# A change to a kernel

A Trainium2 kernel in raw Bass. Each change is traced through the code before it is run; then its result is given, and at the end why.

## The inputs

The reference program's inputs, by name, type and shape:

~~~text
L0_attn_hidden_states: float32 [8, 256, 128]
L0_attn_in_proj_w: float32 [512, 128]
L0_attn_conv_w: float32 [256, 32, 4]
L0_attn_conv_b: float32 [256]
L0_attn_ln_g: float32 [256]
L0_attn_ln_b: float32 [256]
L0_attn_fc_w: float32 [128, 256]
L0_attn_fc_b: float32 [128]
L0_attn_cproj_w: float32 [256, 128]
L0_attn_cproj_b: float32 [256]
L0_attn_out_w: float32 [128, 256]
L0_ffn_gate_w: float32 [8, 128]
L0_ffn_w1: float32 [8, 128, 352]
L0_ffn_w2: float32 [8, 352, 128]
L0_ffn_w3: float32 [8, 128, 352]
L1_attn_Wqkv: float32 [128, 384]
L1_attn_bqkv: float32 [384]
L1_attn_Wout: float32 [128, 128]
L1_attn_bout: float32 [128]
L1_attn_omega: float32 [8, 32]
L1_ffn_w1_w: float32 [512, 128]
L1_ffn_w1_s: float32 [512]
L1_ffn_w2_w: float32 [512, 128]
L1_ffn_w2_s: float32 [512]
L1_ffn_h1_w: float32 [512, 512]
L1_ffn_h1_s: float32 [512]
L1_ffn_h2_w: float32 [512, 512]
L1_ffn_h2_s: float32 [512]
L1_ffn_w3_w: float32 [128, 512]
L1_ffn_w3_s: float32 [128]
~~~

## The kernel

This version passes the check below. Parts that the changes do not touch are left out, as marked.

~~~python
import numpy as np
import concourse.bass as bass
from concourse import mybir
from contextlib import ExitStack
P = 128
BATCHES, SEQ, D = 8, 256, 128
TOKENS = BATCHES * SEQ
TILES = SEQ // P
INNER, TAPS, GROUPS = 256, 4, 8
PAD = TAPS - 1
EXPERTS, TOP_K, HIDDEN = 8, 2, 352
HIDDEN_TILES = -(-HIDDEN // P)
# ... lines 13 to 15 left out
WIDE = D + 2
AT_SCORE, AT_DEST = D, D + 1
ANSWERS = TOKENS * TOP_K + (EXPERTS + DUMMY_TILES) * P
RING, GOT_RING = 8, 6
REGION = TOKENS + P
ROWS = EXPERTS * REGION + DUMMY_TILES * P
HEADS, FEATS = 16, 32
HEAD_DIM = D // HEADS
GROUP_HEADS = P // FEATS
HEAD_GROUPS = HEADS // GROUP_HEADS
FF = 512
FF_TILES = FF // P
ATTENTION_LAG, MLP_LAG = 6, 3
# ... lines 29 to 34 stand in the diff
C_UPTO = C_BASE + EXPERTS
C_TILE = C_UPTO + EXPERTS * EXPERTS
C_ROW = C_TILE + SLOT_TILES
MEMSETS = 5
C_FIRST = C_ROW + SLOT_TILES
C_DEST = C_FIRST + P
C_SPLIT = C_DEST + BATCHES * TILES * TOP_K
C_ALL = C_SPLIT + 3
def steps(engine, count, lag, step, ahead=0, first=0, left=0):
    for i in range(first, lag + 1):
        step(i)
    with engine.Fori(lag + 1, count - ahead) as i:
        step(i)
    for i in range(count - ahead, count + lag - left):
        step(i)
# ... lines 50 to 54 left out
        steps(engine, BATCHES, ATTENTION_LAG, attention_step, left=3)
    last = BATCHES + ATTENTION_LAG - 1
# ... lines 57 to 64 left out
def live(n, count):
    return not isinstance(n, int) or 0 <= n < count
def wait(engine, semaphore, value):
    if not isinstance(value, int) or value > 0:
        engine.wait_ge(semaphore, value)
def build(nc, A, out):
    fp32, f32r, bf16 = mybir.dt.float32, mybir.dt.float32r, mybir.dt.bfloat16
    u32, i32 = mybir.dt.uint32, mybir.dt.int32
    ALU, ACT, AX = mybir.AluOpType, mybir.ActivationFunctionType, mybir.AxisListType
    ctx = ExitStack()
    with ctx:
        def sb(name, shape, dt=fp32):
            return ctx.enter_context(nc.sbuf_tensor("sb_" + name, shape, dt))
        def sems(prefix, names):
            return {n: ctx.enter_context(nc.semaphore(f"{prefix}_{n}")) for n in names.split()}
        routed = nc.dram_tensor("routed", [ROWS, WIDE], fp32).ap()
        answers = nc.dram_tensor("answers", [ANSWERS, D], fp32).ap()
        const = sb("const", [P, C_ALL])
        ident = const[:, C_IDENT:C_IDENT + P]
        first_row = const[:, C_FIRST:C_FIRST + P]
        rows_of = sb("rows_of", [P, BATCHES, TILES * TOP_K, WIDE])
        rows_by_k = rows_of[:, :, :, :].rearrange("p b (t k) c -> p b t k c", k=TOP_K)
        x_in = sb("x_in", [P, BATCHES, TILES * D])
        xT_in = sb("xT_in", [P, BATCHES, PAD + SEQ])
# ... lines 89 to 97 left out
        out_wT = sb("out_wT", [P, 2, D])
        gate_wT = sb("gate_wT", [P, EXPERTS])
# ... lines 100 to 114 left out
        before = sb("before", [P, P], bf16)
        ones_bf = sb("ones_bf", [P, P], bf16)
        ones = sb("ones", [P, FEATS])
        minus_half = sb("minus_half", [P, TILES])
        eps = sb("eps", [P, TILES])
        front_hi = sb("front_hi", [P, TAPS + 1, INNER], f32r)
        front_lo = sb("front_lo", [P, TAPS + 1, INNER], f32r)
        fc_g = sb("fc_g", [P, 2, D])
        conv_b3 = sb("conv_b3", [P, INNER], bf16)
        fc_bias = sb("fc_bias", [P, 1])
# ... lines 125 to 127 left out
        w13_hi = sb("w13_hi", [P, EXPERTS, 2 * HIDDEN], f32r)
        w13_lo = sb("w13_lo", [P, EXPERTS, 2 * HIDDEN], f32r)
        qk_hi, qk_lo = sb("qk_hi", [P, 4, P], f32r), sb("qk_lo", [P, 4, P], f32r)
# ... lines 131 to 141 stand in the diff
        stats = sb("stats", [P, TILES, 6])
        mv = sb("mv", [P, TILES, 2])
        veps = sb("veps", [P, TILES])
        rstd = sb("rstd", [P, TILES])
        stats_h = sb("stats_h", [P, TILES, 6])
        mv_h = sb("mv_h", [P, TILES, 2])
# ... lines 148 to 167 stand in the diff
        n_tiles_s = sb("n_tiles_s", [P, EXPERTS], i32)
        n_tiles = sb("n_tiles", [P, EXPERTS])
        upto_p = sb("upto_p", [P, EXPERTS, EXPERTS])
# ... lines 171 to 180 left out
        starts = [sum(rooms[:n]) for n in range(len(rooms) + 1)]
        stage = sb("stage", [P, max(EXPERTS * 2 * HIDDEN, starts[-1])])
        w13 = stage[:, 0:EXPERTS * 2 * HIDDEN].rearrange("p (e c) -> p e c", e=EXPERTS)
        hid_room, hidT_room, act1_room, rows_in, rows_out, f_res, ff_out = (stage[:, a:b] for a, b in zip(starts, starts[1:]))
        rows_in = rows_in.rearrange("p (j d) -> p j d", d=WIDE)
        rows_out, ff_out = (r.rearrange("p (j d) -> p j d", d=D) for r in (rows_out, ff_out))
        rT_hi, rT_lo = sb("rT_hi", [P, FLY, P], f32r), sb("rT_lo", [P, FLY, P], f32r)
        hid, hidT = (r.rearrange("p (j f) -> p j f", j=FLY) for r in (hid_room, hidT_room))
# ... lines 189 to 201 stand in the diff
        def over(parts, first, n, k):
            return parts[:, :, :].rearrange("p e c -> p (e c)")[:, first:first + n * k].rearrange("p (n k) -> p n k", k=k)
        x3T_hi, x3T_lo = (over(w, 0, BATCHES, SEQ) for w in (w13_hi, w13_lo))
        a_hi, a_lo = (over(w, TOKENS, FF_TILES, SEQ) for w in (w13_hi, w13_lo))
        g_hi, g_lo = (over(w, TOKENS + FF_TILES * SEQ, FF_TILES, SEQ) for w in (w13_hi, w13_lo))
        st_hi, st_lo = (over(w, TOKENS + 2 * FF_TILES * SEQ, 4, SEQ) for w in (w13_hi, w13_lo))
        fi_hi, fi_lo = (over(w, 0, 2, FF) for w in (front_hi, front_lo))
        f_silu = work[:, 0, :].rearrange("p (m t) -> p m t", t=SEQ)
        f_a, f_g = room(x_in)[:, :, 0:SEQ], room(x_in)[:, :, SEQ:]
        f_last = room(xT_in)[:, :, 0:SEQ]
# ... lines 212 to 215 left out
        ps = ctx.enter_context(nc.psum_tensor("ps", [P, 8, 512], fp32))
        in_bank = (1, 2, 3, 1)
        def half_bank(bank, m):
            return ps[:, bank + m % 2, m // 2 * SEQ:(m // 2 + 1) * SEQ]
# ... lines 220 to 227 stand in the diff
        mo_out = [ctx.enter_context(nc.semaphore(f"mo_stored{j}")) for j in range(FLY)]
        mo_in = [ctx.enter_context(nc.semaphore(f"mo_loaded{j}")) for j in range(FLY)]
        at_got = [ctx.enter_context(nc.semaphore(f"at_got{j}")) for j in range(GOT_RING)]
        at = sems("at", "sum1 res mv rstd x2 kept tr x2T lo qk st st_hi st_lo v_mm v_tok v_use"
                  " kf kp qf qp kv_mm kv kv_tr kvT nd den rden att out"
                  " res3 mv3 rstd3 x3 kept3 tr3 x3_hi x3_lo")
        ff = sems("ff", "in_mm silu act a_hi a_lo g1 g_hi g_lo g2 h1_mm h2_mm out_mm res mv rstd out stored")
        block = ctx.enter_context(nc.Block())
        def loaded(engine, table, first, count, most):
            return nc.values_load_multi_w_load_instructions(table[0:1, bass.ds(first, count)], engines=(engine,),
                                                            min_val=0, max_val=most, skip_runtime_bounds_check_because="the table is built within these bounds")[1]
        @block.sync
        def _(sp):
            for tile, src in ((w_h, "w_h"), (conv_bd, "conv_bd")):
                sp.dma_start(tile[:, :, :], A[src]).then_inc(ld["front"], 16)
            sp.dma_start(xT_in[:, 0, :], A["xT"][:, 0, :]).then_inc(ld["x_first"], 16)
# ... lines 244 to 247 left out
            for half, sem in enumerate((ld["w13_a"], ld["w13_b"])):
                part = slice(half * EXPERTS // 2, (half + 1) * EXPERTS // 2)
                sp.dma_start(w13[:, part, :], A["w13"][:, part, :]).then_inc(sem, 16)
# ... lines 251 to 297 left out
        def _(pool):
# ... lines 299 to 303 left out
            def inverse_root(sem_mv, sem, n, mv_, veps_, rstd_, tiles):
                pool.wait_ge(sem_mv, 2 * n)
                nc.gpsimd.tensor_tensor(veps_[:, 0:tiles], mv_[:, 0:tiles, 1], eps[:, 0:tiles], ALU.add).then_inc(sem, 1)
                pool.wait_ge(sem, 2 * n - 1)
                for t in range(0, tiles, TILES):
                    last = nc.gpsimd.tensor_tensor(rstd_[:, t:t + TILES], veps_[:, t:t + TILES], minus_half[:, :], ALU.pow)
                last.then_inc(sem, 1)
            pool.wait_ge(wt["memset"], MEMSETS)
            pool.wait_ge(ld["conv"], 16 * 8)
            pool.wait_ge(ld["const"], 16)
            less = [const[:, C_SPLIT + n:C_SPLIT + n + 1] for n in range(3)]
            nc.gpsimd.tensor_copy(conv_b3[:, :], conv_b[:, :]).then_inc(wt["conv_b3"], 1)
            for n in range(2):
                pool.wait_ge(wt["conv_b3"], 3 * n + 1)
                nc.gpsimd.tensor_scalar(b_part, conv_b3[:, :], less[n], None, ALU.mult).then_inc(wt["conv_b3"], 1)
                pool.wait_ge(wt["conv_b3"], 3 * n + 2)
                nc.gpsimd.tensor_tensor(b_rest, b_rest if n else conv_b[:, :], b_part, ALU.subtract).then_inc(wt["conv_b3"], 1)
                pool.wait_ge(wt["conv_b3"], 3 * n + 3)
                if n == 0:
                    nc.gpsimd.tensor_copy(conv_b3[:, :], b_rest).then_inc(wt["conv_b3"], 1)
                else:
                    nc.gpsimd.tensor_scalar(conv_b3[:, :], b_rest, less[2], None, ALU.mult).then_inc(wt["conv_b3"], 1)
            pool.wait_ge(ld["const"], 16)
# ... lines 327 to 366 stand in the diff
            pool.memset(hid[:, :, :], 0.0).then_inc(wt["hid_zero"], 1)
            def split_qk(i):
                if i == 0:
                    pool.wait_ge(ld["att"], 16 * 7)
                    nc.gpsimd.tensor_copy(qk_hi[:, :, :], qk_w[:, :, :]).then_inc(wt["att_hi"], 1)
                else:
                    pool.wait_ge(wt["att_hi"], 1)
                    nc.gpsimd.tensor_tensor(qk_lo[:, :, :], qk_w[:, :, :], qk_hi[:, :, :].bitcast(fp32), ALU.subtract).then_inc(wt["att_lo"], 1)
            def split_omega(i):
                if i == 0:
                    nc.gpsimd.tensor_copy(om_hi[:, :], omega[:, :]).then_inc(wt["att_hi"], 1)
                else:
                    pool.wait_ge(wt["att_hi"], 2)
                    nc.gpsimd.tensor_tensor(om_lo[:, :], omega[:, :], om_hi[:, :].bitcast(fp32), ALU.subtract).then_inc(wt["att_lo"], 1)
            def split_ff(r, i):
                whole = ff_h[r // FF_TILES][:, r % FF_TILES, :]
# ... lines 383 to 432 left out
            def mlp_rest(i):
# ... lines 434 to 436 left out
                if live(i, BATCHES):
                    for m in range(FF_TILES):
                        pool.wait_ge(ff["a_hi"], FF_TILES * i + m + 1)
                        nc.gpsimd.tensor_tensor(a_lo[:, m, :], f_a[:, m, :], a_hi[:, m, :].bitcast(fp32), ALU.subtract).then_inc(ff["a_lo"], 1)
# ... lines 441 to 443 left out
        def _(act):
            act.dma_start(w_gate[:, :], A["w_gate"]).then_inc(ld["front"], 16)
            act.dma_start(const[:, :], A["const"]).then_inc(ld["const"], 16)
            for tile, src in ((conv_b, "conv_b"), (ln_gb, "ln_gb"), (fc_b, "fc_b"),
                              (cproj_b, "cproj_b"), (gate_wT, "gate_wT")):
                act.dma_start(tile[:, :], A[src]).then_inc(ld["conv"], 16)
            act.wait_ge(ld["front"], 16 * 3)
            nc.scalar.activation(front_hi[:, TAPS, :], w_gate[:, :], ACT.Copy).then_inc(wt["front_hi"], 1)
            for t in range(2):
                act.wait_ge(wt["conv_mm"], t + 1)
# ... lines 454 to 503 stand in the diff
                act.dma_start(routed[bass.ds(end, P), :], A["pad"][e * P:(e + 1) * P, :]).then_inc(wt["zero_rows"], 16)
            def expert_step(i):
                for j in range(FLY):
                    t = FLY * i + j
                    if live(i, SLOT_TILES // FLY):
                        act.wait_ge(mo["tr"], t + 1)
                        wait(act, mo["up"], t - FLY + 1)
                        nc.scalar.activation(rT_hi[:, j, :], ps[:, 0, 0:P], ACT.Copy).then_inc(mo["hi"], 1)
# ... lines 512 to 618 left out
        def _(dve):
# ... lines 620 to 626 left out
            def row_sums(src, stats_, tiles, width, sem):
                for t in range(tiles):
                    last = V.bn_stats(stats_[:, t, :], src[:, t * width:(t + 1) * width])
                last.then_inc(sem, 1)
            def row_moments(stats_, mv_, tiles, sem, n):
                dve.wait_ge(sem, 2 * n - 1)
                alone(dve, carrier["dve"])
                for t in range(tiles):
                    last = V.bn_aggr(mv_[:, t, :], stats_[:, t, :])
                last.then_inc(sem, 1)
            def moments(src, stats_, mv_, tiles, width, sem, n):
                row_sums(src, stats_, tiles, width, sem)
                row_moments(stats_, mv_, tiles, sem, n)
            def normalise(dst, src, mv_, rstd_, tiles, width, sem):
                for t in range(tiles):
                    cols = slice(t * width, (t + 1) * width)
                    last = V.tensor_scalar(dst[:, cols], src[:, cols], mv_[:, t, 0:1], rstd_[:, t:t + 1],
                                           ALU.subtract, ALU.mult)
                last.then_inc(sem, 1)
# ... lines 646 to 651 stand in the diff
                dve.wait_ge(wt["front_hi"], t + 2)
                V.tensor_tensor(front_lo[:, 0:TAPS, t * P:(t + 1) * P], ps[:, t, :].rearrange("p (k o) -> p k o", o=P),
                                front_hi[:, 0:TAPS, t * P:(t + 1) * P].bitcast(fp32), ALU.subtract).then_inc(wt["front_lo"], 1)
            def small_weights():
                dve.wait_ge(wt["small_mm"], 4)
                V.scalar_tensor_tensor(fc_g[:, :, :], ps[:, 3, 0:D].unsqueeze(1).to_broadcast([P, 2, D]), -1.0 / INNER, fc_g[:, :, :],
                                       ALU.mult, ALU.add).then_inc(wt["fc_g"], 1)
                V.tensor_copy(mid_out[:, :], ps[:, 4, 0:D]).then_inc(wt["small"], 1)
                V.tensor_tensor(fc_bias[:, :], ps[:, 6, 0:1], fc_b[:, :], ALU.add).then_inc(wt["small"], 1)
                V.tensor_copy(out_bias[:, :], ps[:, 5, 0:D]).then_inc(wt["small"], 1)
            iota = const[:, C_IOTA:C_IOTA + EXPERTS]
            base = const[:, C_BASE:C_BASE + EXPERTS]
            logits = ps[:, 6, SEQ:SEQ + TILES * EXPERTS].rearrange("p (t e) -> p t e", e=EXPERTS)
            rank_ps = ps[:, 7, 32:32 + TILES * EXPERTS].rearrange("p (t e) -> p t e", e=EXPERTS)
            def best(b):
                dve.wait_ge(g0["logits"], b + 1)
# ... lines 668 to 788 stand in the diff
            V.tensor_scalar(n_tiles_f[:, :], ps[:, 7, 64:64 + EXPERTS], float(P - 1), None, ALU.add).then_inc(tb["step"], 1)
            dve.wait_ge(tb["step"], 1)
            V.tensor_copy(n_tiles_i[:, :], n_tiles_f[:, :]).then_inc(tb["step"], 1)
# ... lines 792 to 796 left out
            V.tensor_tensor(upto_p[:, :, :], const[:, C_UPTO:C_UPTO + EXPERTS * EXPERTS].rearrange("p (a b) -> p a b", b=EXPERTS),
                            n_tiles[:, :].unsqueeze(1).to_broadcast([P, EXPERTS, EXPERTS]), ALU.mult).then_inc(tb["step"], 1)
            V.tensor_scalar(skip_rows[:, :], n_tiles[:, :], -float(P), float(REGION), ALU.mult, ALU.add).then_inc(tb["step"], 1)
            dve.wait_ge(tb["step"], 5)
            V.reduce_sum(upto[:, :], upto_p[:, :, :], axis=AX.X).then_inc(tb["step"], 1)
# ... lines 802 to 870 left out
                    V.tensor_tensor(by_tile(res[:, :]), sum1[:, :, :], x_kept[:, b, :, :], ALU.add).then_inc(at["res"], 1)
# ... lines 872 to 942 left out
                    V.tensor_tensor(by_tile(f_res), by_tile(ps[:, 0, 0:TILES * D]), x_kept[:, b, :, :], ALU.add).then_inc(ff["res"], 1)
# ... lines 944 to 967 left out
        def _(pe):
            mm, transpose = nc.tensor.matmul, nc.tensor.transpose
# ... lines 970 to 978 left out
            def small_weights():
                pe.wait_ge(ld["conv"], 16 * 8)
                for t in range(2):
                    last = mm(ps[:, 4, 0:D], cproj[:, t, :], out_wT[:, t, :], start=t == 0, stop=t == 1)
                last.then_inc(wt["small_mm"], 1)
                for t in range(2):
                    last = mm(ps[:, 6, 0:1], fc_wT[:, t, :], ln_gb[:, 2 + t:3 + t], start=t == 0, stop=t == 1)
                last.then_inc(wt["small_mm"], 1)
                pe.wait_ge(wt["cproj_bb"], 2)
                for t in range(2):
                    last = mm(ps[:, 5, 0:D], cproj_bb[:, t, :], out_wT[:, t, :], start=t == 0, stop=t == 1)
                last.then_inc(wt["small_mm"], 1)
                pe.wait_ge(wt["memset"], MEMSETS)
                pe.wait_ge(wt["fc_g"], 2)
                for t in range(2):
                    last = mm(ps[:, 3, 0:D], ones_all, fc_g[:, t, :], start=t == 0, stop=t == 1)
                last.then_inc(wt["small_mm"], 1)
            def front(b):
                pe.wait_ge(g0["x_lo"], b + 1)
                wait(pe, g0["gate"], b)
                wait(pe, g0["h"], b)
                if b == 0:
                    pe.wait_ge(wt["conv_b3"], 7)
# ... lines 1002 to 1008 stand in the diff
                        mm3(ps[:, t, 0:INNER], x_at(tap), (front_hi[:, tap, :], front_lo[:, tap, :]), False, False)
                    last = mm(ps[:, t, 0:INNER], ones_bf[:, :], conv_b3[:, :], start=False, stop=True)
                last.then_inc(g0["front"], 1)
            def transposes(b):
                pe.wait_ge(g0["h"], b + 1)
                wait(pe, g0["hT"], b)
                for t in range(TILES):
                    for k in range(2):
                        cols = slice((2 * t + k) * P, (2 * t + k + 1) * P)
                        last = transpose(ps[:, 2, cols], h[:, t, k * P:(k + 1) * P], ident)
                last.then_inc(g0["tr"], 1)
            def pre_transposes(b):
                pe.wait_ge(g0["pre"], b + 1)
                wait(pe, g0["mid"], b)
                for t in range(TILES):
                    last = transpose(ps[:, 3, t * P:(t + 1) * P], pre[:, t * D:(t + 1) * D], ident)
                last.then_inc(g0["pre_tr"], 1)
            def output(b):
                pe.wait_ge(g0["mid"], b + 1)
                pe.wait_ge(g0["hT"], b + 1)
                wait(pe, g0["res"], b)
                for t in range(TILES):
# ... lines 1031 to 1084 stand in the diff
            pe.wait_ge(tb["ready"], 1)
            pe.wait_ge(wt["moe_lo"], EXPERTS)
            pe.wait_ge(ld["w2"], 16)
# ... lines 1088 to 1090 left out
            def expert_step(i):
                for j in range(FLY):
# ... lines 1093 to 1104 left out
                    if live(u, SLOT_TILES):
# ... lines 1106 to 1108 left out
                        for w in range(2):
                            cols = slice(w * HIDDEN, (w + 1) * HIDDEN)
# ... lines 1111 to 1136 left out
            def attention_step(i, meanwhile=None):
                b = i - 4
                if live(b, BATCHES):
                    pe.wait_ge(at["st_lo"], 2 * b + 1)
                    wait(pe, at["qp"], b)
                    for t in range(TILES):
                        cols = slice(t * P, (t + 1) * P)
# ... lines 1144 to 1165 left out
                if live(b, BATCHES):
                    pe.wait_ge(at["st_lo"], 2 * b + 2)
                    pe.wait_ge(at["kp"], b + 1)
                    for g in range(HEAD_GROUPS):
                        cols = slice((g % 2) * P, (g % 2 + 1) * P)
# ... lines 1171 to 1220 left out
                if live(b, BATCHES):
                    pe.wait_ge(at["att"], b + 1)
                    for t in range(TILES):
                        dst = ps[:, 7, t * D:(t + 1) * D]
# ... lines 1225 to 1241 left out
            def square_layer(layer, b, tiles, bank, x_hi, x_lo, ready, read, done, exact):
# ... lines 1243 to 1245 left out
                for m in tiles:
                    rows = slice(m * P, (m + 1) * P)
                    wait(pe, read, FF_TILES * b + (m - 1 if m >= 2 else 0))
                    for k in range(FF_TILES):
                        row = layer * FF_TILES + k
# ... lines 1251 to 1299 left out
def layouts(a):
    f = np.float32
    tiled = lambda w: np.ascontiguousarray(w.reshape(-1, P, w.shape[-1]).transpose(1, 0, 2))
    cols = lambda v: np.ascontiguousarray(v.reshape(-1, P).T)
# ... lines 1304 to 1325 left out
    A["out_wT"] = tiled(np.ascontiguousarray(a["L0_attn_out_w"].T))
# ... lines 1327 to 1383 left out
~~~

## The check

Each version is built for the chip and then run in the instruction-level simulator with its race detector on. The run must end, and the outputs must be finite and agree with the reference within bounds. A version can fail by a data race, a semaphore race, a deadlock, NaN or inf, wrong values, a read of memory that it has not written, or a refusal by the build. The simulator fills memory that was never written with NaN and refuses most reads of bytes that still belong to an earlier tile.

## Change 1, to the kernel above

~~~diff
--- before.py
+++ after.py
@@ -29,6 +29,7 @@
 EARLY = 2
 FLY = 3
 EPS = 1e-5
+EXPERTS_AT = {1: (0, 1, 2), 2: (3, 4, 5), 3: (6, 7)}
 C_IDENT, C_BEFORE, C_KVMASK = 0, P, 2 * P
 C_IOTA = 3 * P
 C_BASE = C_IOTA + EXPERTS
@@ -131,11 +132,13 @@
         om_hi, om_lo = sb("om_hi", [P, 2 * P], f32r), sb("om_lo", [P, 2 * P], f32r)
         fh_hi, fh_lo = sb("fh_hi", [P, 2 * FF_TILES, FF], f32r), sb("fh_lo", [P, 2 * FF_TILES, FF], f32r)
         ff_out_w = sb("ff_out_w", [P, FF_TILES, D])
-        xT_hi, xT_lo = sb("xT_hi", [P, PAD + SEQ], f32r), sb("xT_lo", [P, PAD + SEQ], f32r)
+        xT_hi, xT_lo = sb("xT_hi", [P, 2, PAD + SEQ], f32r), sb("xT_lo", [P, 2, PAD + SEQ], f32r)
+        touched = sb("touched", [P, 1])
+        base_row = sb("base_row", [P, TILES, EXPERTS], bf16)
         work = sb("work", [P, 4, TILES * INNER])
         gate, h = (work[:, n, :].rearrange("p (t f) -> p t f", f=INNER) for n in range(2))
         pre, b_rest, ones_all, b_part = work[:, 2, 0:SEQ], work[:, 2, SEQ:], work[:, 3, 0:P], work[:, 3, SEQ:]
-        hT = sb("hT", [P, TILES, 2 * P])
+        hT = sb("hT", [P, 2, TILES, 2 * P])
         mid = sb("mid", [P, SEQ])
         res = sb("res", [P, TILES * D])
         x1T = sb("x1T", [P, SEQ])
@@ -148,20 +151,16 @@
         veps_h = sb("veps_h", [P, TILES])
         rstd_hs = sb("rstd_hs", [P, 2, TILES])
         rstd_h = rstd_hs[:, 0, :]
-        kv_room = sb("kv_room", [P, 2, SEQ])
         top = sb("top", [P, TILES, EXPERTS])
         top_at = sb("top_at", [P, TILES, EXPERTS], u32)
         below = sb("below", [P, TILES, EXPERTS])
         exps = sb("exps", [P, TILES, EXPERTS])
         denom = sb("denom", [P, TILES])
         rdenom = sb("rdenom", [P, TILES])
-        chosen_at = sb("chosen_at", [P, TILES, TOP_K])
         chosen = sb("chosen", [P, TILES * TOP_K, EXPERTS])
         either = sb("either", [P, TILES, EXPERTS], bf16)
         earlier = sb("earlier", [P, TILES, EXPERTS], bf16)
-        rank = sb("rank", [P, TILES, EXPERTS])
         rank_of = sb("rank_of", [P, TILES * TOP_K, EXPERTS])
-        row_f = sb("row_f", [P, TILES * TOP_K])
         row = sb("row", [P, BATCHES, TILES * TOP_K], u32)
         n_tiles_f = sb("n_tiles_f", [P, EXPERTS])
         n_tiles_i = sb("n_tiles_i", [P, EXPERTS], i32)
@@ -189,13 +188,13 @@
         act1 = act1_room[:, 0:FLY * HIDDEN].rearrange("p (j f) -> p j f", j=FLY)
         got = w2[:, :, :, :].rearrange("p e h d -> p (e h d)").rearrange("p (n t k d) -> p n t k d", t=TILES, k=TOP_K, d=D)
         x_kept = rows_by_k[:, :, :, 0, 0:D]
-        kv, kvT = (kv_room[:, n, :].rearrange("p (a f) -> p a f", f=P) for n in range(2))
+        kv, kvT = (hT[:, 0, n, :].rearrange("p (a f) -> p a f", f=P) for n in range(2))
         sum1, v_tok = (work[:, n, 0:SEQ].rearrange("p (t d) -> p t d", d=D) for n in range(2))
         v_use = mid[:, :].rearrange("p (t d) -> p t d", d=D)
         x2, x2T = work[:, 0, SEQ:], work[:, 1, SEQ:]
         den, rden = work[:, 2, 0:SEQ], work[:, 2, SEQ:]
         att, x3 = work[:, 3, 0:SEQ], work[:, 3, SEQ:]
-        x2T_hi, x2T_lo = xT_hi[:, 0:SEQ], xT_lo[:, 0:SEQ]
+        x2T_hi, x2T_lo = xT_hi[:, 0, 0:SEQ], xT_lo[:, 0, 0:SEQ]
         st = hid_room[:, 0:4 * SEQ].rearrange("p (s t) -> p s t", t=SEQ)
         kp = hidT_room[:, 0:TILES * HEADS * FEATS].rearrange("p (t f) -> p t f", t=TILES)
         qp = act1_room[:, 0:HEAD_GROUPS * SEQ].rearrange("p (g t) -> p g t", t=SEQ)
@@ -220,8 +219,8 @@
         ld = sems("ld", "const front x_first x conv w13_a w13_b w2 att ff")
         wt = sems("wt", "before memset dest hid_zero conv_mm front_hi front_lo fc_g conv_b3 cproj_bb small_mm small x_bias zero_rows moe_hi moe_lo att_hi att_lo ff_hi ff_lo fi_hi fi_lo ff_out odd_any odd_mm odd_i")
         g0 = sems("g0", "x_hi x_lo front gate h mv rstd pre tr pre_tr hT fc mid out res"
-                  " mv1 rstd1 x1 kept x1_tr x1T logits choose top_at below exps weigh score"
-                  " rank_mm added rank place row carry sent")
+                  " mv1 rstd1 x1 kept x1_tr x1T logits found top_at below marked both exps weigh score"
+                  " rank_mm added place row carry sent")
         carrier = sems("carrier", "dve pool")
         tb = sems("tb", "count ends step ready")
         mo = sems("mo", "tr hi lo up act1 hid hid_tr hidT down out")
@@ -327,40 +326,41 @@
             nc.gpsimd.tensor_copy(rows_of[:, :, :, AT_DEST].bitcast(u32),
                                   const[:, C_DEST:C_SPLIT].bitcast(u32).rearrange("p (b r) -> p b r", b=BATCHES)).then_inc(wt["dest"], 1)
             pool.wait_ge(wt["dest"], 1)
+            def low_part_of_expert(e):
+                pool.wait_ge(wt["moe_hi"], e + 1)
+                nc.gpsimd.tensor_tensor(w13_lo[:, e, :], w13[:, e, :], w13_hi[:, e, :].bitcast(fp32),
+                                        ALU.subtract).then_inc(wt["moe_lo"], 1)
+            def scatter(b, some):
+                for r in some:
+                    nc.gpsimd.indirect_dma_start(
+                        routed[:, :], bass.IndirectOffsetOnAxis(ap=row[:, b, r:r + 1], axis=0),
+                        rows_of[:, b, r, :], None).then_inc(g0["sent"], 16)
             def route_step(i):
                 b = i - 4
-                if live(b, BATCHES):
+                if live(i, BATCHES):
+                    wait(pool, g0["pre"], i - 1)
+                    inverse_root(g0["mv"], g0["rstd"], i + 1, mv_h, veps_h, rstd_hs[:, i % 2, :], TILES)
+                first = 1 if live(i - 2, BATCHES) else TILES * TOP_K
+                if live(b, BATCHES):
+                    if i >= BATCHES and live(i - 2, BATCHES):
+                        inverse_root(g0["mv1"], g0["rstd1"], i - 1, mv, veps, rstd, TILES)
                     pool.wait_ge(g0["kept"], b + 1)
                     pool.wait_ge(g0["score"], b + 1)
                     pool.wait_ge(g0["row"], b + 1)
                     alone(pool, carrier["pool"])
-                def scatter(b, r):
-                    nc.gpsimd.indirect_dma_start(
-                        routed[:, :], bass.IndirectOffsetOnAxis(ap=row[:, b, r:r + 1], axis=0),
-                        rows_of[:, b, r, :], None).then_inc(g0["sent"], 16)
-                early = TOP_K if i >= BATCHES else 4
-                if live(b, BATCHES):
-                    for r in range(early):
-                        scatter(b, r)
-                if live(i - 2, BATCHES):
+                    scatter(b, range(first))
+                if live(i - 2, BATCHES) and i < BATCHES:
                     inverse_root(g0["mv1"], g0["rstd1"], i - 1, mv, veps, rstd, TILES)
                 if live(b, BATCHES):
-                    for r in range(early, TILES * TOP_K):
-                        scatter(b, r)
-                if live(i, BATCHES):
-                    wait(pool, g0["pre"], i - 1)
-                    inverse_root(g0["mv"], g0["rstd"], i + 1, mv_h, veps_h, rstd_hs[:, i % 2, :], TILES)
+                    scatter(b, range(first, TILES * TOP_K))
                 if i == 0:
                     pool.wait_ge(ld["x"], 32)
                     pool.wait_ge(wt["small"], 3)
                     x_tiles = x_in[:, :, :].rearrange("p b (t d) -> p (b t) d", d=D)
                     nc.gpsimd.tensor_tensor(x_tiles, x_tiles, out_bias[:, :].unsqueeze(1).to_broadcast([P, BATCHES * TILES, D]),
                                             ALU.add).then_inc(wt["x_bias"], 1)
-                e = i - 1
-                if live(e, EXPERTS):
-                    pool.wait_ge(wt["moe_hi"], e + 1)
-                    nc.gpsimd.tensor_tensor(w13_lo[:, e, :], w13[:, e, :], w13_hi[:, e, :].bitcast(fp32),
-                                            ALU.subtract).then_inc(wt["moe_lo"], 1)
+                for e in EXPERTS_AT.get(i, ()):
+                    low_part_of_expert(e)
             for i in range(BATCHES + 4):
                 route_step(i)
             pool.wait_ge(wt["moe_lo"], EXPERTS)
@@ -454,50 +454,50 @@
                 nc.scalar.activation(front_hi[:, 0:TAPS, t * P:(t + 1) * P],
                                      ps[:, t, :].rearrange("p (k o) -> p k o", o=P), ACT.Copy).then_inc(wt["front_hi"], 1)
             def high_part(b):
-                if isinstance(b, int) and b <= 1:
+                if b <= 1:
                     act.wait_ge(ld["x"] if b else ld["x_first"], 16 * (b + 1))
-                wait(act, g0["front"], b)
-                nc.scalar.activation(xT_hi[:, :], xT_in[:, b, :], ACT.Copy).then_inc(g0["x_hi"], 1)
+                wait(act, g0["front"], b - 1)
+                nc.scalar.activation(xT_hi[:, b % 2, :], xT_in[:, b, :], ACT.Copy).then_inc(g0["x_hi"], 1)
             def gate_of(b):
+                nc.scalar.activation(touched[:, :], ones[:, 0:1], ACT.Silu)
                 act.wait_ge(g0["front"], b + 1)
                 wait(act, g0["h"], b)
                 nc.scalar.activation(gate[:, :, :], ps[:, 0:2, INNER:], ACT.Silu).then_inc(g0["gate"], 1)
             high_part(0)
-            gate_of(0)
             high_part(1)
+            act.wait_ge(wt["memset"], MEMSETS)
             def conv_step(i):
-                b = i - 2
-                if live(b, BATCHES):
-                    act.wait_ge(g0["pre_tr"], b + 1)
-                    act.wait_ge(wt["small"], 2)
-                    nc.scalar.activation(mid[:, :], ps[:, 3, 0:SEQ], ACT.Silu, bias=fc_bias[:, 0:1]).then_inc(g0["mid"], 1)
-                b = i - 1
-                if live(b, BATCHES):
-                    act.wait_ge(g0["tr"], b + 1)
-                    wait(act, g0["out"], b)
-                    nc.scalar.activation(hT[:, :, :].rearrange("p t f -> p (t f)"), ps[:, 2, :], ACT.Copy).then_inc(g0["hT"], 1)
-                b = i - 3
-                if live(b, BATCHES):
-                    act.wait_ge(g0["below"], b + 1)
-                    nc.scalar.activation(exps[:, :, :], below[:, :, :], ACT.Exp).then_inc(g0["exps"], 1)
-                if live(i + 1, BATCHES):
-                    gate_of(i + 1)
+                if live(i, BATCHES):
+                    gate_of(i)
                 if live(i + 2, BATCHES):
                     high_part(i + 2)
-                b = i - 2
+                b = i - 3
                 if live(b, BATCHES):
                     act.wait_ge(g0["x1_tr"], b + 1)
                     wait(act, g0["logits"], b)
                     nc.scalar.activation(x1T[:, :], ps[:, 6, 0:SEQ], ACT.Copy).then_inc(g0["x1T"], 1)
-                b = i - 2
-                if live(b, BATCHES):
                     act.wait_ge(g0["x1"], b + 1)
                     nc.scalar.activation(rows_by_k[:, b, :, 1, 0:D], rows_by_k[:, b, :, 0, 0:D], ACT.Copy).then_inc(g0["kept"], 1)
+                b = i - 1
+                if live(b, BATCHES):
+                    act.wait_ge(g0["pre_tr"], b + 1)
+                    act.wait_ge(wt["small"], 2)
+                    wait(act, g0["out"], b)
+                    nc.scalar.activation(mid[:, :], ps[:, 3, 0:SEQ], ACT.Silu, bias=fc_bias[:, 0:1]).then_inc(g0["mid"], 1)
                 if live(i, BATCHES):
-                    first = isinstance(i, int) and i < EXPERTS // 2
-                    act.wait_ge(ld["w13_a"] if first else ld["w13_b"], 16)
-                    nc.scalar.activation(w13_hi[:, i, :], w13[:, i, :], ACT.Copy).then_inc(wt["moe_hi"], 1)
-            steps(act, BATCHES, 3, conv_step, ahead=2)
+                    act.wait_ge(g0["tr"], i + 1)
+                    wait(act, g0["out"], i - 1)
+                    nc.scalar.activation(hT[:, i % 2, :, :].rearrange("p t f -> p (t f)"), ps[:, 2, :], ACT.Copy).then_inc(g0["hT"], 1)
+                b = i - 3
+                if live(b, BATCHES):
+                    act.wait_ge(g0["below"], b + 1)
+                    wait(act, g0["score"], b)
+                    nc.scalar.activation(exps[:, :, :], below[:, :, :], ACT.Exp).then_inc(g0["exps"], 1)
+                for e in EXPERTS_AT.get(i, ()):
+                    act.wait_ge(ld["w13_a"] if e < EXPERTS // 2 else ld["w13_b"], 16)
+                    nc.scalar.activation(w13_hi[:, e, :], w13[:, e, :], ACT.Copy).then_inc(wt["moe_hi"], 1)
+            for i in range(BATCHES + 3):
+                conv_step(i)
             act.wait_ge(tb["ends"], 1)
             for e in range(1, EXPERTS, 2):
                 end = act.value_load(ends[0:1, e:e + 1], min_val=0, max_val=EXPERTS * REGION)
@@ -646,6 +646,8 @@
             V.memset(earlier[:, :, :], 0.0).then_inc(wt["before"], 1)
             dve.wait_ge(ld["const"], 16)
             V.tensor_copy(before[:, :], const[:, C_BEFORE:C_BEFORE + P]).then_inc(wt["before"], 1)
+            V.tensor_scalar(base_row[:, :, :], const[:, C_BASE:C_BASE + EXPERTS].unsqueeze(1).to_broadcast([P, TILES, EXPERTS]),
+                            ident[:, 0:1], None, ALU.mult).then_inc(wt["before"], 1)
             dve.wait_ge(wt["front_hi"], 1)
             V.tensor_tensor(front_lo[:, TAPS, :], w_gate[:, :], front_hi[:, TAPS, :].bitcast(fp32), ALU.subtract).then_inc(wt["front_lo"], 1)
             for t in range(2):
@@ -668,121 +670,118 @@
                 alone(dve, carrier["dve"])
                 for t in range(TILES):
                     last = V.max(top[:, t, :], logits[:, t, :])
-                last.then_inc(g0["choose"], 1)
+                last.then_inc(g0["found"], 1)
             def best_at(b):
-                dve.wait_ge(g0["choose"], 4 * b + 1)
+                dve.wait_ge(g0["found"], b + 1)
                 alone(dve, carrier["dve"])
                 for t in range(TILES):
                     last = V.max_index(top_at[:, t, :], top[:, t, :], logits[:, t, :])
                 last.then_inc(g0["top_at"], 1)
+                wait(dve, g0["exps"], b)
                 V.tensor_tensor(below[:, :, :], top[:, :, :], top[:, :, 0:1].to_broadcast([P, TILES, EXPERTS]),
                                 ALU.subtract).then_inc(g0["below"], 1)
-            def best_numbers(b):
+            by_choice = chosen[:, :, :].rearrange("p (t k) e -> p t k e", k=TOP_K)
+            def mark(b):
                 dve.wait_ge(g0["top_at"], b + 1)
-                V.tensor_copy(chosen_at[:, :, :], top_at[:, :, 0:TOP_K]).then_inc(g0["choose"], 1)
-            def mark(b):
-                dve.wait_ge(g0["choose"], 4 * b + 2)
-                V.tensor_tensor(chosen[:, :, :].rearrange("p (t k) e -> p t k e", k=TOP_K),
-                                iota.unsqueeze(1).unsqueeze(1).to_broadcast([P, TILES, TOP_K, EXPERTS]),
-                                chosen_at[:, :, :].unsqueeze(3).to_broadcast([P, TILES, TOP_K, EXPERTS]),
-                                ALU.is_equal).then_inc(g0["choose"], 1)
+                V.tensor_tensor(by_choice, iota.unsqueeze(1).unsqueeze(1).to_broadcast([P, TILES, TOP_K, EXPERTS]),
+                                top_at[:, :, 0:TOP_K].unsqueeze(3).to_broadcast([P, TILES, TOP_K, EXPERTS]),
+                                ALU.is_equal).then_inc(g0["marked"], 1)
             def mark_both(b):
-                dve.wait_ge(g0["choose"], 4 * b + 3)
+                dve.wait_ge(g0["marked"], b + 1)
                 wait(dve, g0["rank_mm"], b)
-                of_tile = chosen[:, :, :].rearrange("p (t k) e -> p t k e", k=TOP_K)
-                V.tensor_tensor(either[:, :, :], of_tile[:, :, 0, :], of_tile[:, :, 1, :], ALU.add).then_inc(g0["choose"], 1)
+                V.tensor_tensor(either[:, :, :], by_choice[:, :, 0, :], by_choice[:, :, 1, :], ALU.add).then_inc(g0["both"], 1)
             def add_first(b):
-                dve.wait_ge(g0["choose"], 4 * b + 4)
+                dve.wait_ge(g0["both"], b + 1)
+                wait(dve, g0["carry"], b)
                 V.tensor_tensor(earlier[:, 1, :], earlier[:, 0, :], either[:, 0, :], ALU.add).then_inc(g0["added"], 1)
             def weigh_and_place(b):
-                dve.wait_ge(g0["rank_mm"], b + 1)
-                V.tensor_tensor(rank[:, :, :], rank_ps, base.unsqueeze(1).to_broadcast([P, TILES, EXPERTS]),
-                                ALU.add).then_inc(g0["rank"], 1)
                 dve.wait_ge(g0["exps"], b + 1)
                 V.reduce_sum(denom[:, :], exps[:, :, :], axis=AX.X).then_inc(g0["weigh"], 1)
-                dve.wait_ge(g0["rank"], b + 1)
-                V.tensor_tensor(rank_of[:, :, :].rearrange("p (t k) e -> p t k e", k=TOP_K),
-                                chosen[:, :, :].rearrange("p (t k) e -> p t k e", k=TOP_K),
-                                rank[:, :, :].unsqueeze(2).to_broadcast([P, TILES, TOP_K, EXPERTS]),
+                dve.wait_ge(g0["rank_mm"], b + 1)
+                V.tensor_tensor(rank_of[:, :, :].rearrange("p (t k) e -> p t k e", k=TOP_K), by_choice,
+                                rank_ps.unsqueeze(2).to_broadcast([P, TILES, TOP_K, EXPERTS]),
                                 ALU.mult).then_inc(g0["place"], 1)
                 dve.wait_ge(g0["weigh"], 2 * b + 1)
                 V.reciprocal(rdenom[:, :], denom[:, :]).then_inc(g0["weigh"], 1)
-                dve.wait_ge(g0["place"], 2 * b + 1)
-                V.reduce_sum(row_f[:, :], rank_of[:, :, :], axis=AX.X).then_inc(g0["place"], 1)
+                V.tensor_tensor(earlier[:, 0, :], earlier[:, 1, :], either[:, 1, :], ALU.add).then_inc(g0["carry"], 1)
+                dve.wait_ge(g0["place"], b + 1)
+                with nc.allow_low_precision(reason="one term of the sum is a whole number, the rest are zero"):
+                    V.reduce_sum(row[:, b, :], rank_of[:, :, :], axis=AX.X).then_inc(g0["row"], 1)
                 dve.wait_ge(g0["weigh"], 2 * b + 2)
                 V.tensor_tensor(rows_by_k[:, b, :, :, AT_SCORE], exps[:, :, 0:TOP_K],
                                 rdenom[:, :].unsqueeze(2).to_broadcast([P, TILES, TOP_K]), ALU.mult).then_inc(g0["score"], 1)
-                V.tensor_tensor(earlier[:, 0, :], earlier[:, 1, :], either[:, 1, :], ALU.add).then_inc(g0["carry"], 1)
-                dve.wait_ge(g0["place"], 2 * b + 2)
-                V.tensor_copy(row[:, b, :], row_f[:, :]).then_inc(g0["row"], 1)
             h_flat = h[:, :, :].rearrange("p t f -> p (t f)")
             def low_part(b):
                 dve.wait_ge(g0["x_hi"], b + 1)
-                V.tensor_tensor(xT_lo[:, :], xT_in[:, b, :], xT_hi[:, :].bitcast(fp32), ALU.subtract).then_inc(g0["x_lo"], 1)
+                wait(dve, g0["front"], b - 1)
+                V.tensor_tensor(xT_lo[:, b % 2, :], xT_in[:, b, :], xT_hi[:, b % 2, :].bitcast(fp32), ALU.subtract).then_inc(g0["x_lo"], 1)
             low_part(0)
             dve.wait_ge(ld["conv"], 16 * 8)
             for t in range(2):
                 V.tensor_copy(cproj_bb[:, t, :], cproj_b[:, t:t + 1].to_broadcast([P, P])).then_inc(wt["cproj_bb"], 1)
                 V.tensor_scalar(fc_g[:, t, :], fc_wT[:, t, :], ln_gb[:, t:t + 1], None, ALU.mult).then_inc(wt["fc_g"], 1)
+            def gated(b):
+                dve.wait_ge(g0["gate"], b + 1)
+                wait(dve, g0["tr"], b)
+                V.tensor_tensor(h[:, :, :], ps[:, 0:2, 0:INNER], gate[:, :, :], ALU.mult).then_inc(g0["h"], 1)
+            def scaled_product(b):
+                dve.wait_ge(g0["fc"], b + 1)
+                dve.wait_ge(g0["rstd"], 2 * (b + 1))
+                wait(dve, g0["pre_tr"], b)
+                if b == 0:
+                    dve.wait_ge(wt["conv_b3"], 7)
+                for t in range(TILES):
+                    cols = slice(t * D, (t + 1) * D)
+                    last = V.tensor_scalar(pre[:, cols], ps[:, 4, cols], rstd_hs[:, b % 2, t:t + 1], None, ALU.mult)
+                last.then_inc(g0["pre"], 1)
+            def residual(b):
+                dve.wait_ge(g0["out"], b + 1)
+                wait(dve, g0["x1"], b)
+                if b == 0:
+                    dve.wait_ge(wt["x_bias"], 1)
+                V.tensor_tensor(res[:, :], ps[:, 5, 0:SEQ], x_in[:, b, :], ALU.add).then_inc(g0["res"], 1)
+                dve.wait_ge(g0["res"], b + 1)
+                row_sums(res, stats, TILES, D, g0["mv1"])
+            def first_norm(b):
+                dve.wait_ge(g0["rstd1"], 2 * (b + 1))
+                for t in range(TILES):
+                    last = V.tensor_scalar(x_kept[:, b, t, :], res[:, t * D:(t + 1) * D], mv[:, t, 0:1], rstd[:, t:t + 1],
+                                           ALU.subtract, ALU.mult)
+                last.then_inc(g0["x1"], 1)
             def conv_step(i):
-                chosen_now, summed = live(i - 3, BATCHES), live(i - 2, BATCHES)
-                if summed:
-                    b = i - 2
-                    dve.wait_ge(g0["fc"], b + 1)
-                    dve.wait_ge(g0["rstd"], 2 * (b + 1))
-                    wait(dve, g0["pre_tr"], b)
-                    if b == 0:
-                        dve.wait_ge(wt["conv_b3"], 7)
-                    for t in range(TILES):
-                        cols = slice(t * D, (t + 1) * D)
-                        last = V.tensor_scalar(pre[:, cols], ps[:, 4, cols], rstd_hs[:, b % 2, t:t + 1], None, ALU.mult)
-                    last.then_inc(g0["pre"], 1)
-                if live(i, BATCHES):
-                    dve.wait_ge(g0["gate"], i + 1)
-                    wait(dve, g0["tr"], i)
-                    V.tensor_tensor(h[:, :, :], ps[:, 0:2, 0:INNER], gate[:, :, :], ALU.mult).then_inc(g0["h"], 1)
                 if live(i + 1, BATCHES):
                     low_part(i + 1)
-                if chosen_now:
-                    best(i - 3)
-                if summed:
-                    dve.wait_ge(g0["out"], i - 1)
-                    wait(dve, g0["x1"], i - 2)
-                    if isinstance(i, int) and i == 2:
-                        dve.wait_ge(wt["x_bias"], 1)
-                    V.tensor_tensor(res[:, :], ps[:, 5, 0:SEQ], x_in[:, i - 2, :], ALU.add).then_inc(g0["res"], 1)
-                if chosen_now:
-                    best_at(i - 3)
-                if summed:
-                    dve.wait_ge(g0["res"], i - 1)
-                    row_sums(res, stats, TILES, D, g0["mv1"])
-                if chosen_now:
-                    best_numbers(i - 3)
-                if chosen_now:
-                    mark(i - 3)
-                if summed:
-                    row_moments(stats, mv, TILES, g0["mv1"], i - 1)
-                if chosen_now:
-                    mark_both(i - 3)
+                if live(i, BATCHES):
+                    gated(i)
+                if i == 0:
+                    small_weights()
+                if live(i - 1, BATCHES):
+                    scaled_product(i - 1)
                 if live(i, BATCHES):
                     dve.wait_ge(g0["h"], i + 1)
                     row_sums(h_flat, stats_h, TILES, INNER, g0["mv"])
-                if chosen_now:
-                    add_first(i - 3)
+                if live(i - 4, BATCHES) and i <= BATCHES:
+                    weigh_and_place(i - 4)
                 if live(i, BATCHES):
                     wait(dve, g0["rstd"], 2 * i)
                     row_moments(stats_h, mv_h, TILES, g0["mv"], i + 1)
-                if summed:
-                    dve.wait_ge(g0["rstd1"], 2 * (i - 1))
-                    for t in range(TILES):
-                        last = V.tensor_scalar(x_kept[:, i - 2, t, :], res[:, t * D:(t + 1) * D], mv[:, t, 0:1], rstd[:, t:t + 1],
-                                               ALU.subtract, ALU.mult)
-                    last.then_inc(g0["x1"], 1)
-                if isinstance(i, int) and i == 0:
-                    small_weights()
-                if chosen_now:
-                    weigh_and_place(i - 3)
-            for i in range(BATCHES + 3):
+                if live(i - 2, BATCHES):
+                    residual(i - 2)
+                if live(i - 3, BATCHES):
+                    best(i - 3)
+                if live(i - 2, BATCHES):
+                    row_moments(stats, mv, TILES, g0["mv1"], i - 1)
+                if live(i - 3, BATCHES):
+                    best_at(i - 3)
+                if live(i - 4, BATCHES) and i > BATCHES:
+                    weigh_and_place(i - 4)
+                if live(i - 3, BATCHES):
+                    mark(i - 3)
+                    mark_both(i - 3)
+                    add_first(i - 3)
+                if live(i - 2, BATCHES):
+                    first_norm(i - 2)
+            for i in range(BATCHES + 4):
                 conv_step(i)
             dve.wait_ge(tb["count"], 1)
             V.tensor_tensor(ends[:, :], ps[:, 7, 64:64 + EXPERTS], base, ALU.add).then_inc(tb["ends"], 1)
@@ -1002,7 +1001,7 @@
                 for t in range(TILES):
                     def x_at(tap):
                         cols = slice(t * P + tap, t * P + tap + P)
-                        return xT_hi[:, cols], xT_lo[:, cols]
+                        return xT_hi[:, b % 2, cols], xT_lo[:, b % 2, cols]
                     both = [w[:, PAD:, :].rearrange("p k o -> p (k o)") for w in (front_hi, front_lo)]
                     mm3(ps[:, t, :], x_at(PAD), both, True, False)
                     for tap in range(PAD):
@@ -1031,54 +1030,52 @@
                     dst = ps[:, 5, t * D:(t + 1) * D]
                     mm(dst, mid[:, t * P:(t + 1) * P], mid_out[:, :], start=True, stop=False)
                     for k in range(2):
-                        last = mm(dst, hT[:, t, k * P:(k + 1) * P], out_wT[:, k, :], start=False, stop=k == 1)
+                        last = mm(dst, hT[:, b % 2, t, k * P:(k + 1) * P], out_wT[:, k, :], start=False, stop=k == 1)
                 last.then_inc(g0["out"], 1)
-            front(0)
-            small_weights()
+            def rank_of_rows(b):
+                pe.wait_ge(g0["added"], b + 1)
+                wait(pe, g0["place"], b)
+                dst = ps[:, 7, 32:32 + TILES * EXPERTS]
+                mm(dst, ones_bf[:, :], base_row[:, :, :].rearrange("p t e -> p (t e)"), start=True, stop=False)
+                mm(dst, before[:, :], either[:, :, :].rearrange("p t e -> p (t e)"), start=False, stop=False)
+                mm(dst, ones_bf[:, :], earlier[:, :, :].rearrange("p t e -> p (t e)"), start=False, stop=True)\
+                    .then_inc(g0["rank_mm"], 1)
+            def x1_transposes(b):
+                pe.wait_ge(g0["x1"], b + 1)
+                wait(pe, g0["x1T"], b)
+                wait(pe, g0["top_at"], b)
+                for t in range(TILES):
+                    last = transpose(ps[:, 6, t * P:(t + 1) * P], x_kept[:, b, t, :], ident)
+                last.then_inc(g0["x1_tr"], 1)
+            def projection(b):
+                pe.wait_ge(g0["hT"], b + 1)
+                wait(pe, g0["pre"], b)
+                for t in range(TILES):
+                    for k in range(2):
+                        last = mm(ps[:, 4, t * D:(t + 1) * D], hT[:, b % 2, t, k * P:(k + 1) * P], fc_g[:, k, :], start=k == 0, stop=k == 1)
+                last.then_inc(g0["fc"], 1)
+            def gate_logits(b):
+                pe.wait_ge(g0["x1T"], b + 1)
+                for t in range(TILES):
+                    last = mm(ps[:, 6, SEQ + t * EXPERTS:SEQ + (t + 1) * EXPERTS], x1T[:, t * P:(t + 1) * P], gate_wT[:, :],
+                              start=True, stop=True)
+                last.then_inc(g0["logits"], 1)
             def conv_step(i):
-                if isinstance(i, int) and i == 1:
+                if live(i, BATCHES):
+                    front(i)
+                if i == 0:
+                    small_weights()
                     pe.wait_ge(ld["const"], 16)
-                    pe.wait_ge(wt["before"], 2)
-                    pe.wait_ge(wt["memset"], MEMSETS)
+                if i == 1:
+                    pe.wait_ge(wt["before"], 3)
                     pe.wait_ge(wt["small"], 3)
                     pe.wait_ge(wt["fc_g"], 3)
-                for stage, b in ((pre_transposes, i - 2), (transposes, i - 1), (output, i - 2)):
-                    if live(b, BATCHES):
-                        stage(b)
-                if live(i + 1, BATCHES):
-                    front(i + 1)
-                b = i - 3
-                if live(b, BATCHES):
-                    pe.wait_ge(g0["added"], b + 1)
-                    wait(pe, g0["rank"], b)
-                    dst = ps[:, 7, 32:32 + TILES * EXPERTS]
-                    mm(dst, before[:, :], either[:, :, :].rearrange("p t e -> p (t e)"), start=True, stop=False)
-                    mm(dst, ones_bf[:, :], earlier[:, :, :].rearrange("p t e -> p (t e)"), start=False, stop=True)\
-                        .then_inc(g0["rank_mm"], 1)
-                b = i - 2
-                if live(b, BATCHES):
-                    pe.wait_ge(g0["x1"], b + 1)
-                    wait(pe, g0["x1T"], b)
-                    wait(pe, g0["top_at"], b)
-                    for t in range(TILES):
-                        last = transpose(ps[:, 6, t * P:(t + 1) * P], x_kept[:, b, t, :], ident)
-                    last.then_inc(g0["x1_tr"], 1)
-                b = i - 1
-                if live(b, BATCHES):
-                    pe.wait_ge(g0["hT"], b + 1)
-                    wait(pe, g0["pre"], b)
-                    for t in range(TILES):
-                        for k in range(2):
-                            last = mm(ps[:, 4, t * D:(t + 1) * D], hT[:, t, k * P:(k + 1) * P], fc_g[:, k, :], start=k == 0, stop=k == 1)
-                    last.then_inc(g0["fc"], 1)
-                b = i - 2
-                if live(b, BATCHES):
-                    pe.wait_ge(g0["x1T"], b + 1)
-                    for t in range(TILES):
-                        last = mm(ps[:, 6, SEQ + t * EXPERTS:SEQ + (t + 1) * EXPERTS], x1T[:, t * P:(t + 1) * P], gate_wT[:, :],
-                                  start=True, stop=True)
-                    last.then_inc(g0["logits"], 1)
-            for i in range(BATCHES + 3):
+                steady = ((rank_of_rows, 4), (x1_transposes, 3), (projection, 1), (output, 2), (gate_logits, 3), (pre_transposes, 1), (transposes, 0))
+                ending = ((projection, 1), (rank_of_rows, 4), (x1_transposes, 3), (pre_transposes, 1), (output, 2), (gate_logits, 3))
+                for stage, lag in steady if i < BATCHES else ending:
+                    if live(i - lag, BATCHES):
+                        stage(i - lag)
+            for i in range(BATCHES + 4):
                 conv_step(i)
             pe.wait_ge(g0["carry"], BATCHES)
             mm(ps[:, 7, 64:64 + EXPERTS], ones_bf[:, :], earlier[:, 0, :], start=True, stop=True).then_inc(tb["count"], 1)
~~~

### Trace

1. Hunks in order.
- Constants: `EXPERTS_AT` assigns experts 0-2, 3-5, 6-7 to steps 1, 2, 3.
- Buffers: `xT_hi`, `xT_lo`, `hT` get two slots; `touched` and `base_row` (bf16) are new; `kv_room`, `chosen_at`, `rank`, `row_f` go. `kv`, `kvT` move into `hT[:, 0]`, and `x2T_hi/lo` into slot 0.
- Semaphores: `choose` splits into `found`, `marked`, `both`; `rank` goes.
- Pool: inverse roots move ahead, scatters split 1 + 3, expert low parts regrouped.
- ACT: unrolled; dummy Silu into `touched`; new order.
- DVE: `base_row`; `row` (u32) direct from `reduce_sum`; new order, 12 steps.
- PE: slots; base added by matmul in bank 7; `steady` and `ending` orders.

2. Space: `xT` grows 2 x 259 x 4 = 2072 bytes per partition, `hT` 2048; `kv_room` returns 2048. The growth is about 2 KiB and the total cannot be formed from the printed lines.

3. Is the double-buffered `xT` safe? ACT `high_part(2)` writes slot 0 after `wait(act, g0["front"], b - 1)`, front >= 1. Front(0) waited x_lo >= 1, so both readers of slot 0 are finished. DVE `low_part(2)` waits x_hi >= 3 and front >= 1. For b = 7, front >= 6 means front(5), the last user of slot 1. Closed by those waits.

4. `hT`: `hT(2)` waits `out` >= 1. On PE projection(0) is in step 1 and output(0) in step 2; the Trainium skill on TensorE states that matmuls complete in program order, so out = 1 covers both reads. `mid(b)` waits out >= b. `kv` in slot 0: the last conv user is output(6), before the expert phase, and attention follows that. Whether a left-out memset names `kv` is not shown.

5. Does the startup deadlock? Step 0: ACT does high parts 0 and 1, waits memset, then gate_of(0) needs front 1. PE front(0) needs x_lo 1 and conv_b3 7, both free of step 0. DVE: low_part(1), gated(0) after gate 1, then `small_weights` needs small_mm 4. PE issues that right after front(0), needing fc_g 2 and cproj_bb 2, which DVE issued before its loop. PE transposes(0) needs h 1, ACT hT(0) needs tr 1. Pool's first root needs mv 2, which DVE gives at the end of step 0; x_bias needs small 3. No cycle.

6. Step 1: PE front(1) has x_lo 2, gate 1, h 1; then before 3, small 3, fc_g 3 are all issued earlier. Projection(0) has hT 1. DVE gated(1) needs gate 2, from front 2; scaled_product(0) needs fc 1, rstd 2; PE pre_transposes(0) then gets pre 1. ACT mid(0) gets pre_tr 1, hT(1) gets tr 2. Pool needs mv 4, then moe_hi 1 to 3, ACT's last work of step 1. It moves.

7. Steps 2 and 3: residual(0) gets out 1 and x_bias 1; moments bring mv1 to 2; Pool step 2 does rstd 6 then rstd1 2; first_norm(0) makes x1 1. Step 3: PE x1_transposes(0), projection(2), output(1), then gate_logits(0) waits x1T 1, which ACT step 3 gives after gate_of(3) and high_part(5), both satisfied by front 4. DVE best(0) sees logits 1, added reaches 1; ACT exps(0) needs below 1 and runs after hT(3), whose tr 4 needs h 4, DVE's earlier gated(3). No cycle.

8. Step 4, a full one: rank_of_rows(0) needs added 1; DVE weigh(0) comes after row_sums(4) and needs exps 1 and rank_mm 1; moments(4) needs rstd 8. Pool needs mv 10, kept 1, score 1, row 1, then scatters one, does mv1 6, scatters three. DVE's first_norm(2) waits rstd1 6, and residual(2) before it needs out 3. All flow forward.

9. The ending. Step 8: projection(7) hT 8; rank(4) added 5; x1_tr(5) x1 6; pre_tr(7) pre 8, which is DVE's first work of step 8; output(6) mid 7; logits(5) x1T 6. ACT mid(7) needs out 7, after pre_tr on PE. Pool inverse_root 7 needs mv1 14 before its scatter. Step 9: DVE best_at(6) needs exps 6 (ACT step 8); weigh(5) now follows but precedes mark(6), so `chosen` is still batch 5's. ACT exps(6) waits score 6, given by weigh(5). Step 10: rank(6), x1_tr(7), logits(7); ACT's last trip i = 10 gives x1T 8 and exps 8. Step 11: rank(7) and weigh(7), scatter(7). Final carry is 8. Loop lengths agree.

10. PSUM banks. 0/1: front waits gate and h, DVE reads after gate. 2: hT. 3: mid. 4: pre. 5: res. 6: transposes(b) wait x1T >= b and top_at >= b, logits wait x1T >= b + 1, ACT reads after x1_tr, DVE after logits. 7: `wait(pe, g0["place"], b)` covers the single reader `rank_of`. The removed `rank` wait has this replacement. No pair is left unguarded.

11. Same-engine DVE reads: mark waits top_at, mark_both marked, add_first both and carry; the carry add writes `earlier[0]` after rank_mm. `below` waits exps >= b, `exps` waits score >= b, `either` waits rank_mm >= b. first_norm reads mv after rstd1, so the next moments cannot disturb Pool. The `rstd_hs` slot is guarded by pre >= i - 1.

12. `touched`: repeated ACT writes with no own semaphore. Between two of them stands the wait for tr i + 1, which follows h, which follows gate, itself after the earlier touch on a strict FIFO engine. `ones` is read after the memset wait. Nothing reads `touched`.

13. Is bf16 enough for the base? REGION is 2048 + 128 = 2176 = 17 x 128. `ends` is counts plus base with at most EXPERTS * REGION, which suggests base = e x 2176; the largest, 7 x 17 x 128 = 119 x 128, needs 7 bits, exact in bf16. The scalar `ident[:, 0:1]` leaves only partition 0, so the ones matmul adds it once. `start=True` is on this first matmul only. Exact in fp32 PSUM.

14. Are operands legal? `mark` mixes fp32 iota with u32 `top_at`; the skill says integer operands are converted and exact below 2^24, and indices are below 8. `row` is a u32 output of a sum of one nonzero whole number under 17408; the low-precision guard is wrapped by `nc.allow_low_precision`. `rank_ps` is the only PSUM input of its instruction. All start in quadrant 0. A builder objection to mixed dtypes is not shown.

15. Experts: `w13_hi` for e < 4 waits w13_a, else w13_b; Pool waits moe_hi e + 1; `hid` memset still follows moe_lo 8. Scatter waits kept, score, row as before and covers ranges 0..first and first..4, each once.

16. Weighing: no cycle, unguarded buffer or inexact value turned up. The riskiest new access is `hT[:, i % 2]`, closed by `wait(act, g0["out"], i - 1)`; next is the u32 `reduce_sum`, closed by the low-precision guard. Residual doubt lies in hidden lines and builder dtype checks. The forecast is a pass.

Verdict before the run: it passes the check (chance of passing: 80 in 100).

### Result

The version passed the check.

## Why change 1 passed

A near version deadlocked:

~~~text
DeadlockException: Deadlock detected!
simulate(): machine quiescent with 15 timeline(s) still parked — deadlock:
  Core 0: DVE waits for an instruction of its own.
  The program has branches, so an instruction said to be still to come may never run.
  Core 0: DVE is stuck at I-2751 (TensorTensor, kernel.py:696): g0_carry (Sem170) is 5 and must be >= 6. DVE I-2758 (TensorTensor, kernel.py:706) would add 1, but comes 4 instr
~~~

From that version to this one:

~~~diff
--- before.py
+++ after.py
@@ -774,9 +774,10 @@
                 if live(i - 3, BATCHES):
                     best_at(i - 3)
+                if live(i - 4, BATCHES) and i > BATCHES:
+                    weigh_and_place(i - 4)
+                if live(i - 3, BATCHES):
                     mark(i - 3)
                     mark_both(i - 3)
                     add_first(i - 3)
-                if live(i - 4, BATCHES) and i > BATCHES:
-                    weigh_and_place(i - 4)
                 if live(i - 2, BATCHES):
                     first_norm(i - 2)
~~~

DVE's order in the last steps is the weakest place. `add_first(b)` has `wait(dve, g0["carry"], b)`, and `carry` is incremented only inside `weigh_and_place`, on the same engine. So `weigh_and_place(b - 1)` must be issued before `add_first(b)`.

Up to step 8 this holds through `if live(i - 4, BATCHES) and i <= BATCHES:`, which stands early in the step; step 8 gives `carry` 5. In step 9 the branch `i > BATCHES` issues `weigh_and_place(5)`, and this version puts it before `mark(6)`, `mark_both(6)` and `add_first(6)`.

The near version had it after them. `add_first(6)` then waited for `carry` 6, which only the later `weigh_and_place(5)` could give. That is the message: `g0_carry` "is 5 and must be >= 6", and the DVE TensorTensor I-2758 "would add 1" but comes later on DVE itself. The rule comes from the code and the message; the Trainium skill states that VectorE's queue is strict FIFO, so a chip would likely stop there too (not run).

The order also protects data: `mark(6)` rewrites `chosen` and `mark_both(6)` rewrites `either`, which `weigh_and_place(5)` still reads.

The trace in hindsight. The forecast was right. Step 9 decided it: it put weigh(5) before mark(6) in step 9 of the loop, although its reason was the contents of `chosen`. Step 11 listed the wait of `add_first` on `carry` but did not trace 5 against 6, the count on which the near version stopped. Step 13 inferred the base as e x 2176 from `REGION` and the bound on `ends`, since the lines that fill the table are left out, and step 4 left open an unseen memset of `kv`. The pass settles for the build and simulator the mixed-dtype operands and the u32 `reduce_sum` of step 14.

To carry over. When a software pipeline's stages are reordered for its last steps, check each wait whose increment comes from the same in-order engine: the incrementing stage must be issued earlier in that branch too, as `weigh_and_place(b - 1)` before `add_first(b)` here.
